# A change to a kernel

A Trainium2 kernel in raw Bass for eight cores. Each change is traced through the code before it is run; then its result is given, and at the end why.

## The inputs

From the reference program:

~~~python
kernel_name = 'mk_seq_postln_d1_jaxref_1024_0453b4'
def setup_inputs(seed: int = 0):
    np.random.seed(seed)
    _w = jnp.asarray
    def _L0_attn_setup():
        import jax, jax.numpy as jnp
        import numpy as np
        D_MODEL = 1024
        N_HEADS = 16
        D_LATENT = 256
        HEAD_DIM = D_MODEL // N_HEADS
        def apply_rope(x):
            B, T, H, D = x.shape
            inv_freq = 1.0 / 10000.0 ** (jnp.arange(0, D, 2, dtype=jnp.float32) / D)
            t = jnp.arange(T, dtype=jnp.float32)
            freqs = t[:, None] * inv_freq[None, :]
            sin_f = jnp.sin(freqs)[None, :, None, :]
            cos_f = jnp.cos(freqs)[None, :, None, :]
            x1, x2 = jnp.split(x, 2, axis=-1)
            return jnp.concatenate([x1 * cos_f - x2 * sin_f, x1 * sin_f + x2 * cos_f], axis=-1)
        key = jax.random.key(seed)
        ks = jax.random.split(key, 10)
        B, T = (4, 4096)
        s = lambda fan_in: 1.0 / np.sqrt(fan_in)
        return {'x': jax.random.normal(ks[0], (B, T, D_MODEL), dtype=jnp.float32), 'Wq': jax.random.normal(ks[1], (D_MODEL, D_MODEL), dtype=jnp.float32) * s(D_MODEL), 'bq': jnp.zeros((D_MODEL,), jnp.float32), 'Wdown': jax.random.normal(ks[2], (D_MODEL, D_LATENT), dtype=jnp.float32) * s(D_MODEL), 'bdown': jnp.zeros((D_LATENT,), jnp.float32), 'Wup': jax.random.normal(ks[3], (D_LATENT, 2 * D_MODEL), dtype=jnp.float32) * s(D_LATENT), 'bup': jnp.zeros((2 * D_MODEL,), jnp.float32), 'Wout': jax.random.normal(ks[4], (D_MODEL, D_MODEL), dtype=jnp.float32) * s(D_MODEL), 'bout': jnp.zeros((D_MODEL,), jnp.float32)}
    _L0_attn_in = _L0_attn_setup()
    def _L0_ffn_setup():
        import jax, jax.numpy as jnp
        import numpy as np
        DIM = 1024
        HIDDEN = 3072
        SCALE = 1.0 / 127.0
        def _dequant(w_int, dtype):
            return w_int.astype(dtype) * jnp.asarray(SCALE, dtype)
        key = jax.random.key(seed)
        k_x, k_g, k_u, k_d = jax.random.split(key, 4)
        x = jax.random.normal(k_x, (4, 2048, DIM), dtype=jnp.float32)
        w_gate = jax.random.randint(k_g, (HIDDEN, DIM), -127, 128, dtype=jnp.int32)
        w_up = jax.random.randint(k_u, (HIDDEN, DIM), -127, 128, dtype=jnp.int32)
        w_down = jax.random.randint(k_d, (DIM, HIDDEN), -127, 128, dtype=jnp.int32)
        return {'x': x, 'w_gate': w_gate, 'w_up': w_up, 'w_down': w_down}
    _L0_ffn_in = _L0_ffn_setup()
    _d = {
        "L0_attn_x": _L0_attn_in["x"],
        "L0_attn_Wq": _L0_attn_in["Wq"],
        "L0_attn_bq": _L0_attn_in["bq"],
        "L0_attn_Wdown": _L0_attn_in["Wdown"],
        "L0_attn_bdown": _L0_attn_in["bdown"],
        "L0_attn_Wup": _L0_attn_in["Wup"],
        "L0_attn_bup": _L0_attn_in["bup"],
        "L0_attn_Wout": _L0_attn_in["Wout"],
        "L0_attn_bout": _L0_attn_in["bout"],
        "L0_ffn_w_gate": _L0_ffn_in["w_gate"],
        "L0_ffn_w_up": _L0_ffn_in["w_up"],
        "L0_ffn_w_down": _L0_ffn_in["w_down"],
    }
    _x0 = _d["L0_attn_x"]
    _d["L0_attn_x"] = jax.random.normal(jax.random.fold_in(jax.random.key(seed), 1), (4, 8192, 1024), dtype=_x0.dtype)
    del _x0
    return _d
~~~

## The kernel

This version passes the check below. Parts that the changes do not touch are left out, as marked.

~~~python
import contextlib
import numpy as np
import concourse.bass as bass
import concourse.mybir as mybir
from concourse.bass_utils import run_bass_kernel_spmd
F32 = mybir.dt.float32
BF16 = mybir.dt.bfloat16
I32 = mybir.dt.int32
U16 = mybir.dt.uint16
AF = mybir.ActivationFunctionType
ALU = mybir.AluOpType
AX = mybir.AxisListType
NCORES = 8
D = 1024
NH = 16
HD = 64
DL = 256
FF = 3072
TPC = 4096
ST = 512
NST = TPC // ST
XC = D // 128
NCH = TPC // 128
MT = FF // 128
EPS = 1e-5
SCL_FF = 1.0 / (127.0 * 127.0)
LN_SET = "natural_log_exp_and_others"
SILU_SET = "silu_and_others"
QTR = [
    [("lat", 0, 0), ("lat", 1, 0), ("q", 0, 0), ("q", 1, 0)],
    [("k", 0, 0), ("q", 2, 0), ("k", 1, 0), ("q", 3, 0), ("k", 2, 0), ("k", 3, 0)],
    [("v", 0, 0), ("q", 4, 0), ("v", 0, 1), ("k", 4, 0), ("v", 1, 0), ("q", 5, 0), ("v", 1, 1),
     ("k", 5, 0)],
    [("v", 2, 0), ("q", 6, 0), ("v", 2, 1), ("k", 6, 0), ("v", 3, 0), ("q", 7, 0), ("v", 3, 1),
     ("k", 7, 0)],
]
USES = [u for quarter in QTR for u in quarter]
NU = len(USES)
QBASE = [sum(len(x) for x in QTR[:k]) for k in range(4)]
def on_act(kind, a):
    return kind in ("lat", "q", "k")
def on_dve(kind, a):
    return kind in ("k", "v") or (kind == "q" and a % 2 == 0)
ABEF = [sum(on_act(u[0], u[1]) for u in USES[:n]) for n in range(NU + 1)]
VBEF = [sum(on_dve(u[0], u[1]) for u in USES[:n]) for n in range(NU + 1)]
def a_through(n):
    return (n // NU) * ABEF[NU] + ABEF[n % NU + 1]
def v_through(n):
    return (n // NU) * VBEF[NU] + VBEF[n % NU + 1]
def use_no(st, kind, a, b=0):
    return st * NU + USES.index((kind, a, b))
def build_nc():
    nc = bass.Bass("TRN2", target_bir_lowering=False)
    xt_d = nc.dram_tensor("xt", [NST, 128, XC * ST], F32, kind="ExternalInput")
    x_d = nc.dram_tensor("x", [TPC, D], F32, kind="ExternalInput")
    wq_d = nc.dram_tensor("wq", [128, 8192], F32, kind="ExternalInput")
    wdl_d = nc.dram_tensor("wdl", [128, 2048], F32, kind="ExternalInput")
    wupk_d = nc.dram_tensor("wupk", [128, 2048], F32, kind="ExternalInput")
    wupv_d = nc.dram_tensor("wupv", [128, 2048], F32, kind="ExternalInput")
    wout_d = nc.dram_tensor("wout", [128, 8192], F32, kind="ExternalInput")
    wg_d = nc.dram_tensor("wg", [128, 24576], I32, kind="ExternalInput")
    wu_d = nc.dram_tensor("wu", [128, 24576], I32, kind="ExternalInput")
    wdn_d = nc.dram_tensor("wdn", [128, 24576], I32, kind="ExternalInput")
    bias_d = nc.dram_tensor("bias", [128, 32], F32, kind="ExternalInput")
    bv_d = nc.dram_tensor("bv", [128, D], F32, kind="ExternalInput")
    bout_d = nc.dram_tensor("bout", [128, D], F32, kind="ExternalInput")
    id_d = nc.dram_tensor("idm", [128, 128], F32, kind="ExternalInput")
    y_d = nc.dram_tensor("y", [TPC, D], F32, kind="ExternalOutput")
    v_s = nc.dram_tensor("v_s", [TPC, D], BF16)
    x1_s = nc.dram_tensor("x1_s", [TPC, D], BF16)
    x1t_s = nc.dram_tensor("x1t_s", [NST, 128, 4 * D], BF16)
    ctx = contextlib.ExitStack()
    E = ctx.enter_context
    with ctx:
        BASE = 16512
        def sb(name, off, shape, dt):
            return nc.alloc_sbuf_tensor_at(name, [128, shape], dt, offset=BASE + off)
        wg = sb("wg", 0, 24576, BF16)
        U0 = 49152
        wq = sb("wq", U0, 8192, BF16)
        wdl = sb("wdl", U0 + 16384, 2048, BF16)
        wupk = sb("wupk", U0 + 20480, 2048, BF16)
        wupv = sb("wupv", U0 + 24576, 2048, BF16)
        xT = [sb(f"xT{i}", U0 + 28672 + 8192 * i, 4096, BF16) for i in range(2)]
        lat = sb("lat", U0 + 45056, 1024, BF16)
# ... lines 86 to 88 left out
        wout = sb("wout", D0, 8192, BF16)
        Q = [sb(f"Q{i}", D0 + 16384 + 16384 * i, 4096, BF16) for i in range(2)]
        K = [sb(f"K{i}", D0 + 24576 + 16384 * i, 4096, BF16) for i in range(2)]
        wdn = sb("wdn", D0, 24576, BF16)
        x1Tb0 = sb("x1Tb0", 147456, 4096, BF16)
        C0 = 155648
        bias = sb("bias_sb", C0, 32, F32)
        ident = sb("ident", C0 + 128, 128, BF16)
        odd = sb("odd", C0 + 384, 256, U16)
        O0 = C0 + 896
        xk = [sb(f"xk{i}", O0 + 4096 * i, 1024, F32) for i in range(3)]
        V = [sb(f"V{i}", O0 + 12288 + 2048 * i, 1024, BF16) for i in range(2)]
        PT = [sb(f"PT{i}", O0 + 16384 + 4096 * i, 2048, BF16) for i in range(2)]
        avn = [sb(f"avn{i}", O0 + 24576 + 2048 * i, 1024, BF16) for i in range(2)]
        x1 = [sb(f"x1_{i}", O0 + 28672 + 2048 * i, 1024, BF16) for i in range(2)]
        x1t = [sb(f"x1t{i}", O0 + 32768 + 2048 * i, 1024, BF16) for i in range(2)]
        bout = sb("bout_sb", O0 + 36864, 1024, F32)
# ... lines 106 to 123 left out
        x1Tb1 = sb("x1Tb1", O0 + 24576, 4096, BF16)
        x1k = [sb(f"x1k{i}", O0 + 32768 + 2048 * i, 1024, BF16) for i in range(2)]
        r2 = [sb(f"r2_{i}", O0 + 36864 + 4096 * i, 1024, F32) for i in range(3)]
        sil = [sb(f"sil{i}", O0 + 49152 + 1024 * i, 512, BF16) for i in range(2)]
        x1Tb = [x1Tb0, x1Tb1]
        vtok = [vtok0, vtok1]
        bq, bdl, bk = bias[:, 0:8], bias[:, 8:10], bias[:, 10:18]
        par, eps = bias[:, 18:20], bias[:, 20:21]
        S = E(nc.psum_tensor("S", [128, 2048], F32))
        PR = [E(nc.psum_tensor(f"PR{i}", [128, 512], F32)) for i in range(3)]
        X = E(nc.psum_tensor("X", [128, 512], F32))
        DB = PR + [X]
        def sem(name):
            return E(nc.semaphore(name))
        d_c, d_xT, d_wdl = sem("d_c"), [sem("d_xT0"), sem("d_xT1")], sem("d_wdl")
        d_wq = [sem(f"d_wq{m}") for m in range(8)]
# ... lines 140 to 143 left out
        d_vs, d_v = [sem("d_vs0"), sem("d_vs1")], [sem("d_v0"), sem("d_v1")]
# ... lines 145 to 150 left out
        a_pr, a_s, a_ex, a_av, a_ln, a_rs, a_nb, a_x1, a_t = (
            sem("a_pr"), sem("a_s"), sem("a_ex"), sem("a_av"), sem("a_ln"), sem("a_rs"),
            sem("a_nb"), sem("a_x1"), sem("a_t"))
# ... lines 154 to 156 left out
        v_pr, v_cp, v_mx, v_sub, v_sum, v_rc, v_r2c, v_p, v_pt = (
            sem("v_pr"), sem("v_cp"), sem("v_mx"), sem("v_sub"), sem("v_sum"), sem("v_rc"),
            sem("v_r2c"), sem("v_p"), sem("v_pt"))
# ... lines 160 to 163 left out
        def quarter_of(i):
            st = i // 4 + 1
            if st >= NST:
                return st, 0, []
            return st, st * NU + QBASE[i % 4], QTR[i % 4]
        with nc.Block() as blk:
            @blk.tensor
            def _(pe):
                def project(n, st, kind, a, b):
                    out = PR[n % 3][:, :]
                    if n >= 3:
                        if a_through(n - 3):
                            pe.wait_ge(a_pr, a_through(n - 3))
                        if v_through(n - 3):
                            pe.wait_ge(v_pr, v_through(n - 3))
                    x = xT[st % 2]
                    if kind == "lat":
                        if a == 0:
                            pe.wait_ge(d_xT[st % 2], 16 * (st // 2 + 1))
                            pe.wait_ge(d_wdl, 16)
                        for c in range(8):
                            mm = pe.matmul(out, wdl[:, a * 1024 + c * 128:a * 1024 + (c + 1) * 128],
                                           x[:, c * 512:(c + 1) * 512], start=(c == 0), stop=(c == 7))
                    elif kind == "q":
                        pe.wait_ge(d_wq[a], 16)
                        for c in range(8):
                            mm = pe.matmul(out, wq[:, a * 1024 + c * 128:a * 1024 + (c + 1) * 128],
                                           x[:, c * 512:(c + 1) * 512], start=(c == 0), stop=(c == 7))
                    elif kind == "k":
                        pe.wait_ge(d_wk, 16)
                        pe.wait_ge(a_pr, a_through(use_no(st, "lat", 1)))
                        for c in range(2):
                            mm = pe.matmul(out, wupk[:, a * 256 + c * 128:a * 256 + (c + 1) * 128],
                                           lat[:, c * 512:(c + 1) * 512], start=(c == 0), stop=(c == 1))
                    else:
                        pe.wait_ge(d_wv, 16)
                        pe.wait_ge(a_pr, a_through(use_no(st, "lat", 1)))
                        for c in range(2):
                            mm = pe.matmul(out, lat[:, c * 512 + a * 128:c * 512 + (a + 1) * 128],
                                           wupv[:, c * 1024 + b * 512:c * 1024 + (b + 1) * 512],
                                           start=(c == 0), stop=(c == 1))
                    mm.then_inc(p_pr, 1)
                def scores(c):
                    st, ck = c // 4, c % 4
                    pe.wait_ge(a_pr, a_through(NU * (st + 1) - 1))
                    pe.wait_ge(v_pr, v_through(NU * (st + 1) - 1))
                    if c >= 1:
                        pe.wait_ge(a_s, 4 * c)
# ... lines 212 to 216 left out
                    for g in range(8):
                        col = ck * 1024 + g * 128
                        for hf in range(2):
                            o = ((g // 4) * 2 + hf) * 512 + (g % 4) * 128
                            mm = pe.matmul(S[:, o:o + 128],
                                           Q[st % 2][64 * hf:64 * hf + 64, col:col + 128],
                                           K[st % 2][64 * hf:64 * hf + 64, col:col + 128],
                                           start=True, stop=True)
                    mm.then_inc(p_s, 1)
                def weigh_values(c):
                    pe.wait_ge(v_pt, 4 * (c + 1))
                    pe.wait_ge(d_v[c % 2], 16 * (c // 2 + 1))
                    if c + 1 < NCH:
                        pe.wait_ge(a_s, 4 * (c + 2))
# ... lines 231 to 233 left out
                    for g in range(8):
                        for hf in range(2):
                            b = ((g // 4) * 2 + hf) * 4 + g % 4
                            n = hf * 8 + g
                            mm = pe.matmul(S[64 * hf:64 * hf + 64, g * 128:(g + 1) * 128],
                                           V[c % 2][:, n * 64:(n + 1) * 64],
                                           PT[c % 2][:, b * 128:(b + 1) * 128],
                                           start=True, stop=True)
                    mm.then_inc(p_av, 1)
                def project_out(c):
                    pe.wait_ge(a_av, c + 1)
# ... lines 245 to 250 left out
                    for hf in range(2):
                        for j in range(8):
                            mm = pe.matmul(S[:, 1024 + hf * 512:1536 + hf * 512],
                                           avn[c % 2][:, j * 128:(j + 1) * 128],
                                           wout[:, j * 1024 + hf * 512:j * 1024 + (hf + 1) * 512],
                                           start=(j == 0), stop=(j == 7))
                        mm.then_inc(p_wo, 1)
                def turn(c):
                    pe.wait_ge(a_x1, c + 1)
                    if c >= 1:
                        pe.wait_ge(a_t, c)
                    if c == 0:
                        pe.wait_ge(d_id, 16)
                    xo = X[:, :].bitcast(BF16)
                    for j in range(8):
                        mm = pe.transpose(xo[:, j * 128:(j + 1) * 128],
                                          x1[c % 2][:, j * 128:(j + 1) * 128], ident[:, :])
                    mm.then_inc(p_t, 1)
                for i in range(-4, NCH + 3):
                    if 0 <= i < NCH:
# ... lines 271 to 280 left out
                for st in range(NST):
                    x = x1Tb[st % 2][:, :].rearrange("p (k j t) -> p k j t", k=4, j=8)
                    for m in range(MT):
# ... lines 284 to 294 left out
                        for j in range(8):
                            mm = pe.matmul(S[:, o:o + 512],
                                           wg[:, m * 1024 + j * 128:m * 1024 + (j + 1) * 128],
                                           x[:, :, j, :], start=(j == 0), stop=(j == 7))
                        mm.then_inc(p_g, 1)
                        if n == 0:
                            pe.wait_ge(d_wu, 16 * MT)
                        if n >= 2:
                            pe.wait_ge(v_h, n - 1)
                        for j in range(8):
                            mm = pe.matmul(S[:, 1024 + o:1536 + o],
                                           wu[:, m * 1024 + j * 128:m * 1024 + (j + 1) * 128],
                                           x[:, :, j, :], start=(j == 0), stop=(j == 7))
                        mm.then_inc(p_u, 1)
                    for t in range(4):
                        for hf in range(2):
# ... lines 311 to 315 left out
                            for k in range(MT):
                                if t == 0 and hf == 0:
                                    pe.wait_ge(v_h, MT * st + k + 1)
                                mm = pe.matmul(DB[n % 4][:, :],
                                               h[:, k * 512 + t * 128:k * 512 + (t + 1) * 128],
                                               wdn[:, k * 1024 + hf * 512:k * 1024 + (hf + 1) * 512],
                                               start=(k == 0), stop=(k == MT - 1))
                            mm.then_inc(p_dn, 1)
            @blk.scalar
            def _(act):
                def evict(n, st, kind, a, b):
                    if not on_act(kind, a):
                        return
                    src = PR[n % 3]
                    act.wait_ge(p_pr, n + 1)
                    if kind == "lat":
                        act.activation(lat[:, a * 512:(a + 1) * 512], src[:, :], AF.Identity,
                                       bias=bdl[:, a:a + 1]).then_inc(a_pr, 1)
                    else:
                        dst, bs = (Q, bq) if kind == "q" else (K, bk)
                        for e in range(1 if on_dve(kind, a) else 2):
                            i_ = src[64 * e:64 * e + 64, :].rearrange(
                                "p (k f n t) -> p f k n t", k=4, f=2, t=2)
                            for hf in range(2):
                                o = dst[st % 2][64 * hf:64 * hf + 64, :].rearrange(
                                    "p (k n g t) -> p g k n t", k=4, g=16, t=2)
                                op = act.activation(o[:, 2 * a + e], i_[:, hf],
                                                    AF.Identity, bias=bs[64 * e:64 * e + 64, a:a + 1])
                        op.then_inc(a_pr, 1)
                def pick_even(c):
                    act.wait_ge(p_s, c + 1)
                    if c >= 2:
                        act.wait_ge(v_sub, c - 1)
                    for b in range(4):
                        i_ = S[32 * b:32 * b + 32, :].rearrange("p (n b g t) -> p n b g t",
                                                                b=4, g=16, t=2)
                        o = Sc[c % 2][32 * b:32 * b + 32, :].rearrange("p (n g) -> p n g", g=16)
                        act.activation(o, i_[:, :, b, :, 0], AF.Copy).then_inc(a_s, 1)
                def exps(c):
                    act.wait_ge(v_sub, c + 1)
                    if c >= 1:
                        act.wait_ge(v_p, c)
                    act.activation(Eb[:, :], Sm[:, :], AF.Exp, scale=0.125).then_inc(a_ex, 1)
                def collect(c):
                    act.wait_ge(p_av, c + 1)
                    if c >= 2:
                        act.wait_ge(p_wo, 2 * (c - 1))
                    for hf in range(2):
                        i_ = S[64 * hf:64 * hf + 64, 0:1024].rearrange(
                            "p (n j e t) -> p j n e t", j=8, e=2, t=2)
                        for e in range(2):
                            o = avn[c % 2][64 * e:64 * e + 64, :].rearrange(
                                "p (j f n t) -> p j f n t", j=8, f=2, t=2)
                            op = act.activation(o[:, :, hf], i_[:, :, :, e, :], AF.Copy)
                    op.then_inc(a_av, 1)
                def scale_of(c):
                    act.wait_ge(v_st, c + 1)
                    if c >= 1:
                        act.wait_ge(a_x1, c)
                    act.activation(lnv[:, :], mv[c % 2][:, 1:2], AF.Ln, bias=eps).then_inc(a_ln, 1)
                    act.wait_ge(a_ln, c + 1)
                    act.activation(rstd[:, :], lnv[:, :], AF.Exp, scale=-0.5).then_inc(a_rs, 1)
                    act.wait_ge(a_rs, c + 1)
                    act.activation(nmb[:, :], nm[c % 2][:, :], AF.Identity,
                                   scale=rstd[:, :]).then_inc(a_nb, 1)
                def normalise(c):
                    act.wait_ge(a_nb, c + 1)
                    if c >= 2:
                        act.wait_ge(p_t, c - 1)
                        act.wait_ge(d_x1[c % 2], 16 * (c // 2))
                    act.activation(x1[c % 2][:, :], xk[c % 3][:, :], AF.Identity, bias=nmb[:, :],
                                   scale=rstd[:, :]).then_inc(a_x1, 1)
                def turned(c):
                    act.wait_ge(p_t, c + 1)
                    if c >= 2:
                        act.wait_ge(d_x1t[c % 2], 16 * (c // 2))
                    act.activation(x1t[c % 2][:, :], X[:, :].bitcast(BF16),
                                   AF.Copy).then_inc(a_t, 1)
                act.preload_act_table_set(LN_SET)
                act.wait_ge(d_c, 16)
                for i in range(-4, NCH + 4):
                    st, n0, uses = quarter_of(i)
                    todo = [(n0 + j,) + u for j, u in enumerate(uses)]
                    def some(k):
                        for n, kind, a, b in todo[:k]:
                            evict(n, st, kind, a, b)
                        del todo[:k]
                    if 0 <= i < NCH:
                        pick_even(i)
# ... lines 405 to 408 left out
                    some(1)
                    if 0 <= i - 3 < NCH:
                        normalise(i - 3)
                    some(1)
                    if 0 <= i - 4 < NCH:
                        turned(i - 4)
                    some(8)
                    if 1 <= i <= NCH:
                        collect(i - 1)
                def finish_tile(n):
                    act.wait_ge(v_st2, n + 1)
                    if n >= 1:
                        act.wait_ge(a_y, n)
                    act.activation(lnv[:, :], mv[n % 2][:, 1:2], AF.Ln, bias=eps).then_inc(a_ln2, 1)
                    act.wait_ge(a_ln2, n + 1)
                    act.activation(rstd[:, :], lnv[:, :], AF.Exp, scale=-0.5).then_inc(a_rs2, 1)
                    act.wait_ge(a_rs2, n + 1)
                    act.activation(nmb[:, :], nm[n % 2][:, :], AF.Identity,
                                   scale=rstd[:, :]).then_inc(a_nb2, 1)
                    act.wait_ge(a_nb2, n + 1)
                    act.activation(r2[n % 3][:, :], r2[n % 3][:, :], AF.Identity, bias=nmb[:, :],
                                   scale=rstd[:, :]).then_inc(a_y, 1)
# ... lines 431 to 441 left out
                    for n in range(max(4 * st - 1, 0), 4 * st + 3):
                        finish_tile(n)
                finish_tile(4 * NST - 1)
            @blk.vector
            def _(ve):
                def evict(n, st, kind, a, b):
                    if not on_dve(kind, a):
                        return
                    ve.wait_ge(p_pr, n + 1)
                    if kind == "v":
                        c = 4 * st + a
                        if c >= 2 and b == 0:
                            ve.wait_ge(d_vs[c % 2], 32 * (c // 2))
                        ve.tensor_tensor(vtok[c % 2][:, b * 512:(b + 1) * 512], PR[n % 3][:, :],
                                         bvt[:, b * 512:(b + 1) * 512], ALU.add
                                         ).then_inc(v_pr, 1)
                        return
                    dst, bs = (Q, bq) if kind == "q" else (K, bk)
                    i_ = PR[n % 3][64:128, :].rearrange("p (k f n t) -> p f k n t", k=4, f=2, t=2)
                    for hf in range(2):
                        o = dst[st % 2][64 * hf:64 * hf + 64, :].rearrange(
                            "p (k n g t) -> p g k n t", k=4, g=16, t=2)
                        op = ve.tensor_scalar(o[:, 2 * a + 1], i_[:, hf],
                                              bs[64:128, a:a + 1], None, ALU.add)
                    op.then_inc(v_pr, 1)
                def pick_odd(c):
                    for b in range(4):
                        i_ = S[32 * b:32 * b + 32, :].rearrange("p (n b g t) -> p n b g t",
                                                                b=4, g=16, t=2)
                        o = Sc[c % 2][32 * b:32 * b + 32, :].rearrange("p (n g) -> p n g", g=16)
                        k = odd[32 * b:32 * b + 32, :].rearrange("p (n g) -> p n g", g=16)
                        ve.wait_ge(a_s, 4 * c + b + 1)
                        ve.copy_predicated(o, k, i_[:, :, b, :, 1]).then_inc(v_cp, 1)
                    s3 = Sc[c % 2][:, :].rearrange("p (n g) -> p n g", g=16)
                    ve.wait_ge(v_cp, 4 * (c + 1))
                    ve.tensor_reduce(mx[:, :], s3, AX.X, ALU.max).then_inc(v_mx, 1)
                    ve.wait_ge(v_mx, c + 1)
                    if c >= 1:
                        ve.wait_ge(a_ex, c)
                    ve.tensor_tensor(Sm[:, :].rearrange("p (n g) -> p n g", g=16), s3,
                                     mx[:, :].unsqueeze(2).broadcast_to([128, 16, 16]),
                                     ALU.subtract).then_inc(v_sub, 1)
                def sums(c):
                    e3 = Eb[:, :].rearrange("p (n g) -> p n g", g=16)
                    ve.wait_ge(a_ex, c + 1)
                    ve.tensor_reduce(sm[:, :], e3, AX.X, ALU.add).then_inc(v_sum, 1)
                    ve.wait_ge(v_sum, c + 1)
                    ve.reciprocal(rc[:, :], sm[:, :]).then_inc(v_rc, 1)
                    ve.wait_ge(v_rc, c + 1)
                    ve.tensor_tensor(rc2[:, :].rearrange("p (n e) -> p n e", e=2),
                                     rc[:, :].unsqueeze(2).broadcast_to([128, 16, 2]),
                                     par.unsqueeze(1).broadcast_to([128, 16, 2]),
                                     ALU.mult).then_inc(v_r2c, 1)
                def probs(c):
                    e4 = Eb[:, :].rearrange("p (n g) -> p n g", g=16).unsqueeze(3)
                    r4 = rc2[:, :].rearrange("p (n e) -> p n e", e=2).unsqueeze(2)
                    ve.wait_ge(v_r2c, c + 1)
                    if c >= 1:
                        ve.wait_ge(v_pt, 4 * c)
                    ve.tensor_tensor(Pb[:, :].rearrange("p (n g e) -> p n g e", e=2, g=16),
                                     e4.broadcast_to([128, 16, 16, 2]),
                                     r4.broadcast_to([128, 16, 16, 2]), ALU.mult).then_inc(v_p, 1)
                def turn(c, b):
                    if b == 0:
                        ve.wait_ge(v_p, c + 1)
                        if c >= 2:
                            ve.wait_ge(p_av, c - 1)
                        else:
                            ve.wait_ge(v_z, c + 1)
                    o = PT[c % 2][32 * b:32 * b + 32, :].rearrange("p (n c) -> p n c", c=128)
                    i_ = Pb[32 * b:32 * b + 32, :].rearrange("p (n c) -> p n c", c=32)
                    ve.transpose(o[:, :, 32 * b:32 * b + 32], i_).then_inc(v_pt, 1)
                def residual(c):
                    x = xk[c % 3]
                    ve.wait_ge(g_xb, c + 1)
                    for hf in range(2):
                        ve.wait_ge(p_wo, 2 * c + hf + 1)
                        ve.tensor_tensor(x[:, hf * 512:(hf + 1) * 512],
                                         S[:, 1024 + hf * 512:1536 + hf * 512],
                                         x[:, hf * 512:(hf + 1) * 512], ALU.add).then_inc(v_wo, 1)
                    if c >= 1:
                        ve.wait_ge(v_mv, c)
                    for hf in range(2):
                        ve.wait_ge(v_wo, 2 * c + hf + 1)
                        ve.bn_stats(st6[0][:, 6 * hf:6 * hf + 6],
                                    x[:, hf * 512:(hf + 1) * 512]).then_inc(v_bn, 1)
                    ve.wait_ge(v_bn, 2 * (c + 1))
                    if c >= 2:
                        ve.wait_ge(a_nb, c - 1)
                    ve.bn_aggr(mv[c % 2][:, :], st6[0][:, :].rearrange("p (a b) -> p a b", b=6)
                               ).then_inc(v_mv, 1)
                    ve.wait_ge(v_mv, c + 1)
                    ve.tensor_scalar(nm[c % 2][:, :], mv[c % 2][:, 0:1], -1.0, None,
                                     ALU.mult).then_inc(v_st, 1)
                ve.memset(PT[0][:, :], 0.0).then_inc(v_z, 1)
                ve.memset(PT[1][:, :], 0.0).then_inc(v_z, 1)
                ve.wait_ge(d_c, 16)
                ve.tensor_copy(odd[:, :], par[:, 1:2].broadcast_to([128, 256])).then_inc(v_odd, 1)
                ve.wait_ge(d_bv, 16)
                ve.wait_ge(v_odd, 1)
                for i in range(-4, NCH + 2):
                    st, n0, uses = quarter_of(i)
                    todo = [(n0 + j,) + u for j, u in enumerate(uses)]
                    def some(k):
                        for n, kind, a, b in todo[:k]:
                            evict(n, st, kind, a, b)
                        del todo[:k]
                    on = 0 <= i < NCH
                    if on:
# ... lines 551 to 555 left out
                    if on:
                        probs(i)
                    some(1)
                    for b in range(4):
                        if on:
                            turn(i, b)
                        some(1 if b < 3 else 8)
                    if 0 <= i - 2 < NCH:
                        residual(i - 2)
                ve.wait_ge(a_x1, NCH)
                ve.wait_ge(a_t, NCH)
                for b in range(2):
                    ve.wait_ge(d_x1[b], 16 * (NCH // 2))
                    ve.wait_ge(d_x1t[b], 16 * (NCH // 2))
                for st in range(NST):
# ... lines 571 to 579 left out
                    for t in range(4):
# ... lines 581 to 585 left out
                        for hf in range(2):
                            ve.wait_ge(p_dn, 2 * n + hf + 1)
                            ve.scalar_tensor_tensor(
                                r[:, hf * 512:(hf + 1) * 512], DB[(2 * n + hf) % 4][:, :], SCL_FF,
                                x1k[n % 2][:, hf * 512:(hf + 1) * 512], ALU.mult,
                                ALU.add).then_inc(v_r2, 1)
                            ve.wait_ge(v_r2, 2 * n + hf + 1)
                            if n >= 1 and hf == 0:
# ... lines 594 to 605 left out
            def _(sp):
                sp.dma_start(bias[:, :], bias_d[:, :]).then_inc(d_c, 16)
                sp.dma_start(bvt[:, :], bv_d[:, :]).then_inc(d_bv, 16)
                sp.dma_start(bout[:, :], bout_d[:, :]).then_inc(d_bo, 16)
                for i in range(-4, NCH + 4):
                    if 0 <= i < NCH:
                        sp.wait_ge(d_vs[i % 2], 32 * (i // 2 + 1))
                        if i >= 2:
                            sp.wait_ge(p_av, i - 1)
                        sp.dma_start(V[i % 2][:, :].rearrange("p (n d) -> p n d", d=64),
                                     v_s[i * 128:(i + 1) * 128, :].rearrange(
                                         "(n t) (g d) -> (t g) n d", t=8, d=64)
                                     ).then_inc(d_v[i % 2], 16)
                        if i >= 3:
                            sp.wait_ge(a_x1, i - 2)
                        sp.dma_start(xk[i % 3][:, :], x_d[i * 128:(i + 1) * 128, :]
                                     ).then_inc(d_xk[i % 3], 16)
                    if 0 <= i - 3 < NCH:
                        c = i - 3
                        sp.wait_ge(a_x1, c + 1)
                        sp.dma_start(x1_s[c * 128:(c + 1) * 128, :], x1[c % 2][:, :]
                                     ).then_inc(d_x1[c % 2], 16)
                    if 0 <= i - 4 < NCH:
                        c = i - 4
                        sp.wait_ge(a_t, c + 1)
                        sp.dma_start(x1t_s[c // 4, :, (c % 4) * 1024:(c % 4 + 1) * 1024],
                                     x1t[c % 2][:, :]).then_inc(d_x1t[c % 2], 16)
                    st, n0, uses = quarter_of(i)
                    for j, (kind, a, b) in enumerate(uses):
                        if kind == "v" and b == 1:
                            c = 4 * st + a
                            sp.wait_ge(v_pr, v_through(n0 + j))
                            rows = v_s[c * 128:(c + 1) * 128, :].rearrange(
                                "(k x) (g t d) -> t k (x g) d", x=2, t=2, d=64)
                            for t in range(2):
                                sp.dma_start(rows[t], vtok[c % 2][t:128:2, :].rearrange(
                                    "p (g d) -> p g d", d=64)).then_inc(d_vs[c % 2], 16)
                    if i == 12:
                        for b in range(2):
                            sp.wait_ge(d_x1t[b], 32)
                        sp.dma_start(x1Tb0[:, :], x1t_s[0, :, :]).then_inc(d_x1T[0], 16)
                def residual_in(n):
                    if n >= 2:
                        sp.wait_ge(v_r2, 2 * (n - 1))
                    sp.dma_start(x1k[n % 2][:, :], x1_s[n * 128:(n + 1) * 128, :]
                                 ).then_inc(d_x1k[n % 2], 16)
                def tile_out(n):
                    sp.wait_ge(a_y, n + 1)
                    sp.dma_start(y_d[n * 128:(n + 1) * 128, :], r2[n % 3][:, :]
                                 ).then_inc(d_y[n % 3], 16)
                for b in range(2):
                    sp.wait_ge(d_x1[b], 16 * (NCH // 2))
                    sp.wait_ge(d_x1t[b], 16 * (NCH // 2))
                sp.wait_ge(p_t, NCH)
                for st in range(NST):
                    if st + 1 < NST:
                        if st:
                            sp.wait_ge(p_u, MT * st)
                        sp.dma_start(x1Tb[(st + 1) % 2][:, :], x1t_s[st + 1, :, :]
                                     ).then_inc(d_x1T[(st + 1) % 2], 16)
# ... lines 666 to 674 left out
                for b in range(3):
                    sp.wait_ge(d_y[b], 16 * ((4 * NST - b + 2) // 3))
            @blk.gpsimd
            def _(gp):
                def load_x(st):
                    if st >= 2:
                        gp.wait_ge(p_pr, NU * (st - 1))
                    gp.dma_start(xT[st % 2][:, :], xt_d[st, :, :]).then_inc(d_xT[st % 2], 16)
                def load_up(k):
                    for m in range(5 * k, min(5 * k + 5, MT)):
                        gp.dma_start(wu[:, m * 1024:(m + 1) * 1024],
                                     wu_d[:, m * 1024:(m + 1) * 1024]).then_inc(d_wu, 16)
                gp.dma_start(wdl[:, :], wdl_d[:, :]).then_inc(d_wdl, 16)
                load_x(0)
                for m in range(8):
                    gp.dma_start(wq[:, m * 1024:(m + 1) * 1024], wq_d[:, m * 1024:(m + 1) * 1024]
                                 ).then_inc(d_wq[m], 16)
                    if m == 1:
                        gp.dma_start(wupk[:, :], wupk_d[:, :]).then_inc(d_wk, 16)
                    if m == 3:
                        gp.dma_start(wupv[:, :], wupv_d[:, :]).then_inc(d_wv, 16)
                gp.dma_start(wout[:, :], wout_d[:, :]).then_inc(d_wo, 16)
                load_x(1)
                gp.dma_start(ident[:, :], id_d[:, :]).then_inc(d_id, 16)
                gp.wait_ge(d_bo, 16)
                for i in range(NCH):
                    if i % 4 == 0 and i // 4 + 2 < NST:
                        load_x(i // 4 + 2)
                    gp.wait_ge(d_xk[i % 3], 16 * (i // 3 + 1))
                    gp.tensor_tensor(xk[i % 3][:, :], xk[i % 3][:, :], bout[:, :],
                                     ALU.add).then_inc(g_xb, 1)
                    if 2 <= i < 26:
                        m = i - 2
                        gp.dma_start(wg[:, m * 1024:(m + 1) * 1024],
                                     wg_d[:, m * 1024:(m + 1) * 1024]).then_inc(d_wg, 16)
                    if i == NCH - 4:
                        gp.wait_ge(p_pr, NU * NST)
                        gp.wait_ge(d_vs[0], 32 * (NCH // 2))
                    if i >= NCH - 4:
                        load_up(i - NCH + 4)
                gp.wait_ge(d_v[1], 16 * (NCH // 2))
                load_up(4)
                gp.wait_ge(p_s, NCH)
                gp.wait_ge(p_wo, 2 * NCH)
                for m in range(MT):
                    gp.dma_start(wdn[:, m * 1024:(m + 1) * 1024],
                                 wdn_d[:, m * 1024:(m + 1) * 1024]).then_inc(d_wdn, 16)
    return nc
def _lhsT_pieces(W):
    K, M = W.shape
    kc, mt = K // 128, M // 128
    return np.ascontiguousarray(
        W.reshape(kc, 128, mt, 128).transpose(1, 2, 0, 3).reshape(128, mt * kc * 128))
def _rows(W):
    K, M = W.shape
    return np.ascontiguousarray(
        W.reshape(K // 128, 128, M).transpose(1, 0, 2).reshape(128, K // 128 * M))
def kernel(L0_attn_x, L0_attn_Wq, L0_attn_bq, L0_attn_Wdown, L0_attn_bdown,
# ... lines 733 to 736 left out
    bq = np.asarray(L0_attn_bq, dtype=np.float32)
    Wd = np.asarray(L0_attn_Wdown, dtype=np.float32)
    bd = np.asarray(L0_attn_bdown, dtype=np.float32)
# ... lines 740 to 744 left out
    wu = np.asarray(L0_ffn_w_up, dtype=np.int32)
    wdn = np.asarray(L0_ffn_w_down, dtype=np.int32)
    Wu3 = Wu.reshape(DL, NH, 2 * HD)
    Wuk = Wu3[:, :, :HD].reshape(DL, D)
    Wuv = Wu3[:, :, HD:].reshape(DL, D)
    bu3 = bu.reshape(NH, 2 * HD)
    bias = np.zeros((128, 32), dtype=np.float32)
    bias[:, 0:8] = bq.reshape(XC, 128).T
    bias[:, 8:10] = bd.reshape(2, 128).T
    bias[:, 10:18] = bu3[:, :HD].reshape(XC, 128).T
    half = np.arange(128) % 2
    bias[:, 18] = 1 - half
    bias[:, 19] = half
    bias[:, 20] = EPS
    common = dict(
        wq=_lhsT_pieces(Wq), wdl=_lhsT_pieces(Wd), wupk=_lhsT_pieces(Wuk),
        wupv=_rows(Wuv), wout=_rows(Wo),
        wg=_lhsT_pieces(np.ascontiguousarray(wg.T)),
        wu=_lhsT_pieces(np.ascontiguousarray(wu.T)),
        wdn=_rows(np.ascontiguousarray(wdn.T)),
        bias=bias, bv=np.ascontiguousarray(np.broadcast_to(bu3[:, HD:].reshape(D), (128, D))),
# ... lines 766 to 783 left out
~~~

## The check

Each version is built for the chip and then run in the instruction-level simulator with its race detector on. The run must end, and the outputs must be finite and agree with the reference within bounds. A version can fail by a data race, a semaphore race, a deadlock, NaN or inf, wrong values, a read of memory that it has not written, or a refusal by the build. The simulator fills memory that was never written with NaN and refuses most reads of bytes that still belong to an earlier tile.

## Change 1, to the kernel above

~~~diff
--- before.py
+++ after.py
@@ -27,20 +27,22 @@
 LN_SET = "natural_log_exp_and_others"
 SILU_SET = "silu_and_others"
 QTR = [
-    [("lat", 0, 0), ("lat", 1, 0), ("q", 0, 0), ("q", 1, 0)],
-    [("k", 0, 0), ("q", 2, 0), ("k", 1, 0), ("q", 3, 0), ("k", 2, 0), ("k", 3, 0)],
-    [("v", 0, 0), ("q", 4, 0), ("v", 0, 1), ("k", 4, 0), ("v", 1, 0), ("q", 5, 0), ("v", 1, 1),
-     ("k", 5, 0)],
-    [("v", 2, 0), ("q", 6, 0), ("v", 2, 1), ("k", 6, 0), ("v", 3, 0), ("q", 7, 0), ("v", 3, 1),
-     ("k", 7, 0)],
+    [("lat", 0, 0), ("lat", 1, 0), ("q", 0, 0), ("q", 1, 0), ("q", 2, 0), ("q", 3, 0)],
+    [("k", 0, 0), ("q", 4, 0), ("k", 1, 0), ("v", 0, 0), ("q", 5, 0), ("k", 2, 0), ("v", 0, 1),
+     ("k", 3, 0), ("q", 6, 0), ("k", 4, 0), ("q", 7, 0)],
+    [("q", 8, 0), ("k", 5, 0), ("v", 1, 0), ("q", 9, 0), ("k", 6, 0), ("v", 1, 1), ("q", 10, 0),
+     ("k", 7, 0), ("k", 8, 0), ("q", 11, 0), ("k", 9, 0)],
+    [("v", 2, 0), ("q", 12, 0), ("k", 10, 0), ("v", 2, 1), ("k", 11, 0), ("q", 13, 0),
+     ("k", 12, 0), ("v", 3, 0), ("k", 13, 0), ("q", 14, 0), ("k", 14, 0), ("v", 3, 1),
+     ("q", 15, 0), ("k", 15, 0)],
 ]
 USES = [u for quarter in QTR for u in quarter]
 NU = len(USES)
 QBASE = [sum(len(x) for x in QTR[:k]) for k in range(4)]
 def on_act(kind, a):
-    return kind in ("lat", "q", "k")
+    return kind == "lat" or (kind == "q" and a % 4 != 3) or (kind == "k" and a % 2 == 1)
 def on_dve(kind, a):
-    return kind in ("k", "v") or (kind == "q" and a % 2 == 0)
+    return not on_act(kind, a)
 ABEF = [sum(on_act(u[0], u[1]) for u in USES[:n]) for n in range(NU + 1)]
 VBEF = [sum(on_dve(u[0], u[1]) for u in USES[:n]) for n in range(NU + 1)]
 def a_through(n):
@@ -61,12 +63,12 @@
     wg_d = nc.dram_tensor("wg", [128, 24576], I32, kind="ExternalInput")
     wu_d = nc.dram_tensor("wu", [128, 24576], I32, kind="ExternalInput")
     wdn_d = nc.dram_tensor("wdn", [128, 24576], I32, kind="ExternalInput")
-    bias_d = nc.dram_tensor("bias", [128, 32], F32, kind="ExternalInput")
+    bias_d = nc.dram_tensor("bias", [128, 48], F32, kind="ExternalInput")
     bv_d = nc.dram_tensor("bv", [128, D], F32, kind="ExternalInput")
     bout_d = nc.dram_tensor("bout", [128, D], F32, kind="ExternalInput")
     id_d = nc.dram_tensor("idm", [128, 128], F32, kind="ExternalInput")
     y_d = nc.dram_tensor("y", [TPC, D], F32, kind="ExternalOutput")
-    v_s = nc.dram_tensor("v_s", [TPC, D], BF16)
+    v_s = nc.dram_tensor("v_s", [NCH, 128, D], BF16)
     x1_s = nc.dram_tensor("x1_s", [TPC, D], BF16)
     x1t_s = nc.dram_tensor("x1t_s", [NST, 128, 4 * D], BF16)
     ctx = contextlib.ExitStack()
@@ -92,10 +94,10 @@
         wdn = sb("wdn", D0, 24576, BF16)
         x1Tb0 = sb("x1Tb0", 147456, 4096, BF16)
         C0 = 155648
-        bias = sb("bias_sb", C0, 32, F32)
-        ident = sb("ident", C0 + 128, 128, BF16)
-        odd = sb("odd", C0 + 384, 256, U16)
-        O0 = C0 + 896
+        bias = sb("bias_sb", C0, 48, F32)
+        ident = sb("ident", C0 + 192, 128, BF16)
+        odd = sb("odd", C0 + 448, 256, U16)
+        O0 = C0 + 960
         xk = [sb(f"xk{i}", O0 + 4096 * i, 1024, F32) for i in range(3)]
         V = [sb(f"V{i}", O0 + 12288 + 2048 * i, 1024, BF16) for i in range(2)]
         PT = [sb(f"PT{i}", O0 + 16384 + 4096 * i, 2048, BF16) for i in range(2)]
@@ -127,8 +129,8 @@
         sil = [sb(f"sil{i}", O0 + 49152 + 1024 * i, 512, BF16) for i in range(2)]
         x1Tb = [x1Tb0, x1Tb1]
         vtok = [vtok0, vtok1]
-        bq, bdl, bk = bias[:, 0:8], bias[:, 8:10], bias[:, 10:18]
-        par, eps = bias[:, 18:20], bias[:, 20:21]
+        bq, bk, bdl = bias[:, 0:16], bias[:, 16:32], bias[:, 32:34]
+        par, eps = bias[:, 34:36], bias[:, 36:37]
         S = E(nc.psum_tensor("S", [128, 2048], F32))
         PR = [E(nc.psum_tensor(f"PR{i}", [128, 512], F32)) for i in range(3)]
         X = E(nc.psum_tensor("X", [128, 512], F32))
@@ -185,16 +187,24 @@
                             mm = pe.matmul(out, wdl[:, a * 1024 + c * 128:a * 1024 + (c + 1) * 128],
                                            x[:, c * 512:(c + 1) * 512], start=(c == 0), stop=(c == 7))
                     elif kind == "q":
-                        pe.wait_ge(d_wq[a], 16)
+                        pe.wait_ge(d_wq[a // 2], 16)
+                        x3 = x[:, :].rearrange("p (c k f t) -> p c f k t", c=8, k=4, f=2)
                         for c in range(8):
-                            mm = pe.matmul(out, wq[:, a * 1024 + c * 128:a * 1024 + (c + 1) * 128],
-                                           x[:, c * 512:(c + 1) * 512], start=(c == 0), stop=(c == 7))
+                            o = (a // 2) * 1024 + c * 128 + (a % 2) * 64
+                            for hf in range(2):
+                                mm = pe.matmul(PR[n % 3][64 * hf:64 * hf + 64, 0:256],
+                                               wq[:, o:o + 64], x3[:, c, hf],
+                                               start=(c == 0), stop=(c == 7))
                     elif kind == "k":
                         pe.wait_ge(d_wk, 16)
                         pe.wait_ge(a_pr, a_through(use_no(st, "lat", 1)))
+                        l3 = lat[:, :].rearrange("p (c k f t) -> p c f k t", c=2, k=4, f=2)
                         for c in range(2):
-                            mm = pe.matmul(out, wupk[:, a * 256 + c * 128:a * 256 + (c + 1) * 128],
-                                           lat[:, c * 512:(c + 1) * 512], start=(c == 0), stop=(c == 1))
+                            o = (a // 2) * 256 + c * 128 + (a % 2) * 64
+                            for hf in range(2):
+                                mm = pe.matmul(PR[n % 3][64 * hf:64 * hf + 64, 0:256],
+                                               wupk[:, o:o + 64], l3[:, c, hf],
+                                               start=(c == 0), stop=(c == 1))
                     else:
                         pe.wait_ge(d_wv, 16)
                         pe.wait_ge(a_pr, a_through(use_no(st, "lat", 1)))
@@ -333,15 +343,9 @@
                                        bias=bdl[:, a:a + 1]).then_inc(a_pr, 1)
                     else:
                         dst, bs = (Q, bq) if kind == "q" else (K, bk)
-                        for e in range(1 if on_dve(kind, a) else 2):
-                            i_ = src[64 * e:64 * e + 64, :].rearrange(
-                                "p (k f n t) -> p f k n t", k=4, f=2, t=2)
-                            for hf in range(2):
-                                o = dst[st % 2][64 * hf:64 * hf + 64, :].rearrange(
-                                    "p (k n g t) -> p g k n t", k=4, g=16, t=2)
-                                op = act.activation(o[:, 2 * a + e], i_[:, hf],
-                                                    AF.Identity, bias=bs[64 * e:64 * e + 64, a:a + 1])
-                        op.then_inc(a_pr, 1)
+                        o = dst[st % 2][:, :].rearrange("p (n g t) -> p g n t", g=16, t=2)
+                        act.activation(o[:, a], src[:, 0:256].rearrange("p (n t) -> p n t", t=2),
+                                       AF.Identity, bias=bs[:, a:a + 1]).then_inc(a_pr, 1)
                 def pick_even(c):
                     act.wait_ge(p_s, c + 1)
                     if c >= 2:
@@ -451,19 +455,15 @@
                     if kind == "v":
                         c = 4 * st + a
                         if c >= 2 and b == 0:
-                            ve.wait_ge(d_vs[c % 2], 32 * (c // 2))
+                            ve.wait_ge(d_vs[c % 2], 128 * (c // 2))
                         ve.tensor_tensor(vtok[c % 2][:, b * 512:(b + 1) * 512], PR[n % 3][:, :],
                                          bvt[:, b * 512:(b + 1) * 512], ALU.add
                                          ).then_inc(v_pr, 1)
                         return
                     dst, bs = (Q, bq) if kind == "q" else (K, bk)
-                    i_ = PR[n % 3][64:128, :].rearrange("p (k f n t) -> p f k n t", k=4, f=2, t=2)
-                    for hf in range(2):
-                        o = dst[st % 2][64 * hf:64 * hf + 64, :].rearrange(
-                            "p (k n g t) -> p g k n t", k=4, g=16, t=2)
-                        op = ve.tensor_scalar(o[:, 2 * a + 1], i_[:, hf],
-                                              bs[64:128, a:a + 1], None, ALU.add)
-                    op.then_inc(v_pr, 1)
+                    o = dst[st % 2][:, :].rearrange("p (n g t) -> p g n t", g=16, t=2)
+                    ve.tensor_scalar(o[:, a], PR[n % 3][:, 0:256].rearrange("p (n t) -> p n t", t=2),
+                                     bs[:, a:a + 1], None, ALU.add).then_inc(v_pr, 1)
                 def pick_odd(c):
                     for b in range(4):
                         i_ = S[32 * b:32 * b + 32, :].rearrange("p (n b g t) -> p n b g t",
@@ -609,13 +609,10 @@
                 sp.dma_start(bout[:, :], bout_d[:, :]).then_inc(d_bo, 16)
                 for i in range(-4, NCH + 4):
                     if 0 <= i < NCH:
-                        sp.wait_ge(d_vs[i % 2], 32 * (i // 2 + 1))
+                        sp.wait_ge(d_vs[i % 2], 128 * (i // 2 + 1))
                         if i >= 2:
                             sp.wait_ge(p_av, i - 1)
-                        sp.dma_start(V[i % 2][:, :].rearrange("p (n d) -> p n d", d=64),
-                                     v_s[i * 128:(i + 1) * 128, :].rearrange(
-                                         "(n t) (g d) -> (t g) n d", t=8, d=64)
-                                     ).then_inc(d_v[i % 2], 16)
+                        sp.dma_start(V[i % 2][:, :], v_s[i, :, :]).then_inc(d_v[i % 2], 16)
                         if i >= 3:
                             sp.wait_ge(a_x1, i - 2)
                         sp.dma_start(xk[i % 3][:, :], x_d[i * 128:(i + 1) * 128, :]
@@ -635,11 +632,12 @@
                         if kind == "v" and b == 1:
                             c = 4 * st + a
                             sp.wait_ge(v_pr, v_through(n0 + j))
-                            rows = v_s[c * 128:(c + 1) * 128, :].rearrange(
-                                "(k x) (g t d) -> t k (x g) d", x=2, t=2, d=64)
-                            for t in range(2):
-                                sp.dma_start(rows[t], vtok[c % 2][t:128:2, :].rearrange(
-                                    "p (g d) -> p g d", d=64)).then_inc(d_vs[c % 2], 16)
+                            rows = v_s[c, :, :].rearrange("(b g t) (n d) -> b t n g d",
+                                                          b=4, t=2, d=64)
+                            for b in range(4):
+                                for t in range(2):
+                                    sp.dma_start(rows[b, t], vtok[c % 2][2 * b + t:128:8, :].rearrange(
+                                        "p (g d) -> p g d", d=64)).then_inc(d_vs[c % 2], 16)
                     if i == 12:
                         for b in range(2):
                             sp.wait_ge(d_x1t[b], 32)
@@ -709,7 +707,7 @@
                                      wg_d[:, m * 1024:(m + 1) * 1024]).then_inc(d_wg, 16)
                     if i == NCH - 4:
                         gp.wait_ge(p_pr, NU * NST)
-                        gp.wait_ge(d_vs[0], 32 * (NCH // 2))
+                        gp.wait_ge(d_vs[0], 128 * (NCH // 2))
                     if i >= NCH - 4:
                         load_up(i - NCH + 4)
                 gp.wait_ge(d_v[1], 16 * (NCH // 2))
@@ -748,14 +746,14 @@
     Wuk = Wu3[:, :, :HD].reshape(DL, D)
     Wuv = Wu3[:, :, HD:].reshape(DL, D)
     bu3 = bu.reshape(NH, 2 * HD)
-    bias = np.zeros((128, 32), dtype=np.float32)
-    bias[:, 0:8] = bq.reshape(XC, 128).T
-    bias[:, 8:10] = bd.reshape(2, 128).T
-    bias[:, 10:18] = bu3[:, :HD].reshape(XC, 128).T
+    bias = np.zeros((128, 48), dtype=np.float32)
+    bias[:, 0:16] = np.tile(bq.reshape(NH, HD).T, (2, 1))
+    bias[:, 16:32] = np.tile(bu3[:, :HD].T, (2, 1))
+    bias[:, 32:34] = bd.reshape(2, 128).T
     half = np.arange(128) % 2
-    bias[:, 18] = 1 - half
-    bias[:, 19] = half
-    bias[:, 20] = EPS
+    bias[:, 34] = 1 - half
+    bias[:, 35] = half
+    bias[:, 36] = EPS
     common = dict(
         wq=_lhsT_pieces(Wq), wdl=_lhsT_pieces(Wd), wupk=_lhsT_pieces(Wuk),
         wupv=_rows(Wuv), wout=_rows(Wo),
~~~

### Trace

1. Hunks in order.
 - QTR goes from 4+6+8+8 uses to 6+11+11+14. `on_act` and `on_dve` become disjoint.
 - `bias_d` is 48 wide and `v_s` is [NCH,128,D].
 - `ident`, `odd` and `O0` shift by 64 bytes. The `bq/bk/bdl/par/eps` columns move.
 - PE projects q/k per head into PR[n%3][64*hf:+64, 0:256].
 - ACT and DVE evict a whole head in one operation.
 - The d_vs waits go from 32 to 128 per pair step. The V load is contiguous and the vtok store uses eight DMAs. GpSimd's d_vs wait changes to match.
 - The host bias table is rebuilt.

2. Counts. The quarters sum to 42 = 2 lat + 16 q + 16 k + 8 v. The heads appear as q 0-3, 4-7, 8-11, 12-15 and k 0-4, 5-9, 10-15, so `USES.index` finds each once. QBASE = 0, 6, 17, 28.

3. PE q operands. For a=5, c=3, o = 2*1024+384+64 = 2496, the second half of column block 2 in `_lhsT_pieces` order, which is head 5. `x3[:, c, hf]` is [128,4,64], 256 columns, matching the 64x256 output. For k, a=15, c=1: 7*256+128+64 = 1984, ending at 2048. `d_wq[a // 2]` stays within 0..7.

4. Do the interleaved groups hf=0 and hf=1 in one bank clear each other's bits? The Trainium skill's PSUM page makes the cleared region the bank times the written quadrants. Partitions 0-63 and 64-127 are different quadrants, and each group has its own start at c=0. The two column tiles may share a bank, since both contract over all 128 rows. No clash.

5. Eviction layout. Old Q[64*hf+d] at (k,n,g,t) held token 128k+64hf+2n+t of head g. The new source column is 64k+2n+t on partition 64*hf+d, and `o[:, a]` with n=128 covers (k,n) merged, so the address is the same. The tiled bias gives b[head a, d] on both halves. ACT and DVE read fp32 PSUM and write bf16 SBUF, both legal.

6. V path. The old composition put token 8n+2b+t, head h at partition 32b+2h+t, column block n. The new source `vtok[2*b+t:128:8]` has 16 rows (token 8n+2b+t), and the destination row is (b g t)=32b+2g+t, column n. Same map. Each side has 16x16x64 elements. Eight DMAs times 16 make 128. For chunk 0 SP waits for 128, for chunk 31 128*16 = 2048, and GpSimd waits for 128*16 on d_vs[0]. vtok reuse at c=2 waits for 128. All agree.

7. Bias memory: 192 bytes, then ident 192..448, then odd 448..960, then O0 = C0+960, with no overlap. par = 34:36 and eps = 36 match the host. The growth is 64 bytes.

8. Q reuse. At i=4 the st=2 heads go to Q[0], last read by scores(3). ACT passes `pick_even(4)` with p_s >= 5 first, and DVE passes `pick_odd(4)` behind a_s (its call is in left-out lines). lat is rewritten only after `p_pr >= n+1`, and MATMULs complete in program order, so earlier readers have finished. Closed.

9. PR reuse. PE before n waits for a_through(n-3) and v_through(n-3). With disjoint engines these count exactly the evictions through n-3, provided each engine performs every one of its evictions in order. Does each engine perform them all?

10. ACT consumes `todo` only through `some(k)`, which does `del todo[:k]`. What remains at the end of iteration i is discarded, because `todo` is rebuilt from `quarter_of(i)`. The printed calls are `some(1)`, `some(1)`, `some(8)`: ten entries, DVE-owned ones included. The old longest quarter was 8, so `some(8)` alone always flushed it. The new quarters of 11 and 14 exceed ten.

11. The left-out ACT lines 405 to 408 may hold another `some`. The calls of `exps` and `scale_of` must also be there, since neither is called elsewhere in the printed loop, and `scale_of` needs its own range guard. `exps` and `scale_of` with guards fill four lines. With `exps` under pick_even's guard, one line is left for a `some`, whose argument is not visible. Fourteen entries would need at least 4 there.

12. Trip i=-2 (st=0, quarter 2, n0=17) with ten entries. Indices 0..9 are consumed and index 10 is ("k",9), n=27. k with a odd belongs to ACT, so it is dropped. Trip i=-1 starts at n=28. ACT's first own entry there is q12 (n=29), which needs p_pr >= 30.

13. PE on that path. Before n=30 it waits for a_pr >= a_through(27), which counts k9. ACT has one increment fewer until it evicts q12 (n=29), and that can supply the missing count, so PE may slip on one step late. The shortage persists: at i=-1 indices 10..13 are k14, v31, q15, k15, and ACT's k15 (index 13) is dropped too, even with two or three extra entries of capacity.

14. Then `scores(0)` waits for `a_pr >= a_through(NU - 1)`, the full ACT count of stage 0. ACT ends i=-1 one or two short. At i=0 ACT first runs `pick_even(0)`, waiting for p_s >= 1, which only `scores(0)` increments. ACT evicts nothing before that wait, so both stand for ever. With capacity 10 to 13 the result is the same.

15. DVE. The printed calls are `some(1)` after probs, three times `some(1)`, then `some(8)`: 12 entries, with more possible in lines 551 to 555. At i=-1 indices 12 and 13 are q15 (DVE, a%4 == 3) and k15 (ACT). With only 12, q15 is dropped and v_pr is short, so `scores` would also hang on it. Two hidden single calls would cover it. PE's project calls lie in left-out lines 271 to 280 and are not judged.

16. Could PE race earlier in the shortage? After k9 is skipped, ACT's q12 increment can release the bank of n=27, which nobody reads, so no conflicting reader exists there. The hang at the first scores is met on every schedule once an ACT-owned use is dropped.

17. Weighing: layouts, counts, banks and DMA totals hold. The fault is the flush `some(8)` left at the old quarter length. A hidden `some` of 4 or more on ACT would rescue it, in which case the riskiest access would be the shared-bank pair, closed by the quadrant rule. Since the hidden span is four lines and mostly spoken for, the forecast is that PE waits in scores(0) for a_pr while ACT waits in pick_even(0) for p_s.

Verdict before the run: it deadlocks (chance of passing: 27 in 100).

### Result

The version deadlocked.

~~~text
DeadlockException: Deadlock detected!
simulate(): machine quiescent with 5 timeline(s) still parked — deadlock:
  Core 0: PE waits for ACT, ACT waits for PE.
  Core 0: PE is stuck at I-491 (EventSemaphore, just after kernel.py:212): a_pr (Sem147) is 16 and must be >= 17. ACT I-11699 (Activation, kernel.py:347) would add 1, but comes 1 instruction after I-11698, where ACT is stuck; 150 more instructions would add to it.
  Core 0: ACT is stuck at I-11698 (EventSemaphore, just before kernel.py:347): p_pr (Sem139) is 32 and must be >= 33. PE I-498 (Matmult, kernel.py:205) would add 1, but comes 7 instructions after I-491, where PE is stuck; 303 more instructions would add to it.
  Core 0: PL is stuck at I-17362 (EventSemaphore, just before kernel.py:680): p_pr (Sem139) is 32 and must be >= 42. PE I-498 (Matmult, kernel.py:205) would add 1, but comes 7 instructions after I-491, where PE is stuck; 303 more instructions would add to it.
  Core 0: SP is stuck at I-16650 (EventSemaphore, just before kernel.py:639): v_pr (Sem163) is 15 and must be >= 19. DVE I-13834 (TensorScalarPtr, kernel.py:465) would add 1, but comes 1 instruction after I-13833, where DVE is stuck; 144 more instructions would add to it.
  Core 0: DVE is stuck at I-13833 (EventSemaphore, just before kernel.py:465): p_pr (Sem139) is 32 and must be >= 35. PE I-498 (Matmult, kernel.py:205) would add 1, but comes 7 instructions after I-491, where PE is stuck; 303 more instructions would add to it.
~~~

## Trying a fix

Step 12 found it: ACT drops `k9` (n=27). PE, before n=32, needs `a_through(29)` = 17, but `a_pr` is 16; ACT waits for `p_pr` 33. Both stop before `scores(0)`. The repair must flush every remaining entry; DVE's printed fixed flush is mended alike.

~~~diff
--- before.py
+++ after.py
@@ -417,5 +417,5 @@
                     if 0 <= i - 4 < NCH:
                         turned(i - 4)
-                    some(8)
+                    some(len(todo))
                     if 1 <= i <= NCH:
                         collect(i - 1)
@@ -560,5 +560,5 @@
                         if on:
                             turn(i, b)
-                        some(1 if b < 3 else 8)
+                        some(1 if b < 3 else len(todo))
                     if 0 <= i - 2 < NCH:
                         residual(i - 2)
~~~

`some(len(todo))` empties every quarter, so ACT makes all 22 increments a stage and DVE all 20, the totals PE waits for. The flush stays before `collect` and `residual`. The risk is PE's left-out order: if it holds late projections behind something ACT or DVE does after its flush, a new cycle appears. The eight V stores and per-head layouts also run fully for the first time. Their counts agree, so passing is likely. Chance of passing: 84 in 100.

The patched version passed the check.

The pass confirms that every use is now evicted in time; nothing was run on a chip. Taking `len(todo)` on ACT cures the fault and keeps all of change 1. The DVE hunk was not tested alone and was not needed: the first message leaves DVE 15+1+144 = 160 = 20*8 increments, so it lost none. The forecast's worry about PE's order rested on left-out lines; the run met no such cycle.

## Why change 1 failed

The rule comes from the code: `todo` is rebuilt each trip, so the takes of each trip must reach the last entry of its quarter that the engine owns, with the other engine's entries before it counted too. Other entries may be dropped without harm. Before change 1 no quarter was longer than 8, so `some(8)` alone emptied it. The waits in the code cannot be met, so a chip would hang too.

The trace in hindsight. The forecast of a deadlock was right. Steps 10 and 12 decided it.

The place of the hang was wrong. Step 14, "ACT ends i=-1 one or two short. At i=0 ACT first runs `pick_even(0)`", and step 17, "PE waits in scores(0) for a_pr while ACT waits in pick_even(0)": neither engine gets that far; PE stops in `project` for n=32, and ACT, still at i=-1, stops in the eviction of n=32. Step 16's "The hang at the first scores" is false likewise.

Steps 11, 14, 15 and 17 rested on left-out lines. The result settles what mattered: no hidden call saved k9 at i=-2, and DVE lost no use. The patched version empties both lists whatever those lines take.

To carry over. When work lists that are rebuilt each trip get longer, or are split differently between engines, compare the position of each engine's last own entry in the list with the sum of that engine's fixed `some(k)` takes on every trip, the prologue trips included. Then follow the lost increment to the first wait that later increments cannot make good. Here the wait before n=30 counts k9 but is met by q12's increment, and the buffer-reuse wait before n=32, five uses after k9, is not met.
